# A change to a kernel

A Trainium2 kernel in Tile. Each change is traced through the code before it is run; then its result is given, and at the end why.

## The reference

~~~python
import numpy as np
import jax
import jax.numpy as jnp
def _softmax(x, axis=-1):
    return jax.nn.softmax(x, axis=axis)
def _gelu(x):
    return jax.nn.gelu(x, approximate=True)
def _silu(x):
    return jax.nn.silu(x)
def _sigmoid(x):
    return jax.nn.sigmoid(x)
def _layernorm(x, axis=-1, eps=1e-05):
    m = jnp.mean(x, axis=axis, keepdims=True)
    v = jnp.var(x, axis=axis, keepdims=True)
    return (x - m) / jnp.sqrt(v + eps)
def _scatter_add(tgt, idx, src, axis=0):
    return tgt.at[idx].add(src)
def _segment_sum(src, seg, n):
    return jax.ops.segment_sum(src, seg, n)
kernel_name = 'mk_prb_d1_jaxref_r4_eb16c9'
def setup_inputs(seed: int=0):
    np.random.seed(seed)
    _w = jnp.asarray
    def _L0_attn_setup():
        import jax, jax.numpy as jnp
        import numpy as np
        D_MODEL = 256
        STATE_DIM = 64
        BATCH = 4
        SEQ_LEN = 1024
        key = jax.random.key(seed)
        k_u, k_B, k_C = jax.random.split(key, 3)
        u = jax.random.normal(k_u, (BATCH, SEQ_LEN, D_MODEL), dtype=jnp.float32)
        log_lambda = jnp.linspace(2.94, 4.6, STATE_DIM, dtype=jnp.float32)
        B_w = jax.random.normal(k_B, (STATE_DIM, D_MODEL), dtype=jnp.float32) / np.sqrt(D_MODEL)
        C_w = jax.random.normal(k_C, (D_MODEL, STATE_DIM), dtype=jnp.float32) / np.sqrt(STATE_DIM)
        D = jnp.ones((D_MODEL,), dtype=jnp.float32)
        return {'u': u, 'log_lambda': log_lambda, 'B_w': B_w, 'C_w': C_w, 'D': D}
    _L0_attn_in = _L0_attn_setup()
    def _L0_ffn_setup():
        import jax, jax.numpy as jnp
        import numpy as np
        B, S, D, E, F = (4, 512, 256, 8, 1024)
        MIN_CAPACITY = 4
        def _make_waff():
            g = D // E
            scale = E / D
            w = np.zeros((E, D), np.float32)
            for i in range(E):
                w[i, i * g:(i + 1) * g] = scale
            return jnp.asarray(w)
        key = jax.random.key(seed)
        ks = jax.random.split(key, 6)
        inputs = jax.random.normal(ks[0], (B, S, D), dtype=jnp.float32)
        W1 = jax.random.normal(ks[1], (E, D, F), dtype=jnp.float32) * (1.0 / np.sqrt(D))
        b1 = jnp.zeros((E, F), dtype=jnp.float32)
        W2 = jax.random.normal(ks[2], (E, F, D), dtype=jnp.float32) * (1.0 / np.sqrt(F))
        b2 = jnp.zeros((E, D), dtype=jnp.float32)
        return {'inputs': inputs, 'waff': _make_waff(), 'W1': W1, 'b1': b1, 'W2': W2, 'b2': b2, 'affinity_threshold': jnp.float32(0.5)}
    _L0_ffn_in = _L0_ffn_setup()
    _d = {'L0_attn_u': _L0_attn_in['u'], 'L0_attn_log_lambda': _L0_attn_in['log_lambda'], 'L0_attn_B_w': _L0_attn_in['B_w'], 'L0_attn_C_w': _L0_attn_in['C_w'], 'L0_attn_D': _L0_attn_in['D'], 'L0_ffn_waff': _L0_ffn_in['waff'], 'L0_ffn_W1': _L0_ffn_in['W1'], 'L0_ffn_b1': _L0_ffn_in['b1'], 'L0_ffn_W2': _L0_ffn_in['W2'], 'L0_ffn_b2': _L0_ffn_in['b2'], 'L0_ffn_affinity_threshold': _L0_ffn_in['affinity_threshold']}
    _x0 = _d['L0_attn_u']
    _d['L0_attn_u'] = jax.random.normal(jax.random.fold_in(jax.random.key(seed), 1), (16, 512, 256), dtype=_x0.dtype)
    del _x0
    return _d
def reference(L0_attn_u, L0_attn_log_lambda, L0_attn_B_w, L0_attn_C_w, L0_attn_D, L0_ffn_waff, L0_ffn_W1, L0_ffn_b1, L0_ffn_W2, L0_ffn_b2, L0_ffn_affinity_threshold):
    def _L0_attn_ref(u, log_lambda, B_w, C_w, D):
        import jax, jax.numpy as jnp
        import numpy as np
        D_MODEL = 256
        STATE_DIM = 64
        BATCH = 4
        SEQ_LEN = 1024
        batch, seq_len, d = u.shape
        Bu = jnp.einsum('bld,nd->bln', u, B_w)
        lam = jax.nn.sigmoid(log_lambda)
        t = jnp.arange(seq_len, dtype=lam.dtype)
        kernel = lam[None, :] ** t[:, None]
        fft_len = 1
        while fft_len < 2 * seq_len:
            fft_len *= 2
        K_hat = jnp.fft.rfft(kernel, n=fft_len, axis=0)
        Bu_hat = jnp.fft.rfft(Bu, n=fft_len, axis=1)
        h_hat = K_hat[None, :, :] * Bu_hat
        h = jnp.fft.irfft(h_hat, n=fft_len, axis=1)[:, :seq_len, :]
        y = jnp.einsum('bln,dn->bld', h, C_w) + D * u
        return y
    def _L0_ffn_ref(inputs, waff, W1, b1, W2, b2, affinity_threshold):
        import jax, jax.numpy as jnp
        import numpy as np
        B, S, D, E, F = (4, 512, 256, 8, 1024)
        MIN_CAPACITY = 4
        def _make_waff():
            g = D // E
            scale = E / D
            w = np.zeros((E, D), np.float32)
            for i in range(E):
                w[i, i * g:(i + 1) * g] = scale
            return jnp.asarray(w)
        num = jnp.einsum('bsd,ed->bse', inputs, waff)
        x_norm = jnp.linalg.norm(inputs, axis=-1, keepdims=True)
        w_norm = jnp.linalg.norm(waff, axis=-1)
        aff = num / (x_norm * w_norm[None, None, :] + 1e-09)
        router_probs = jax.nn.softmax(aff, axis=-1)
        cap = jnp.floor(S * jax.nn.sigmoid(aff.mean() - affinity_threshold)).astype(jnp.int32)
        cap = jnp.minimum(jnp.maximum(cap, MIN_CAPACITY), S)
        tcr = jax.nn.one_hot(jnp.argmax(router_probs, axis=-1), E, dtype=inputs.dtype)
        order = jnp.argsort(-aff, axis=1)
        ranks = jnp.argsort(order, axis=1)
        ecr = (ranks < cap).astype(inputs.dtype)
        dispatch = tcr * ecr
        masks = jnp.moveaxis(dispatch, -1, 0)
        def body(acc, expert):
            W1e, b1e, W2e, b2e, me = expert
            xi = inputs * me[..., None]
            h = jax.nn.gelu(xi @ W1e + b1e, approximate=False)
            return (acc + (h @ W2e + b2e), None)
        out, _ = jax.lax.scan(body, jnp.zeros_like(inputs), (W1, b1, W2, b2, masks))
        return out
    x = L0_attn_u
    xn = _layernorm(x, axis=-1)
    x = x + _L0_attn_ref(xn, L0_attn_log_lambda, L0_attn_B_w, L0_attn_C_w, L0_attn_D) + _L0_ffn_ref(xn, L0_ffn_waff, L0_ffn_W1, L0_ffn_b1, L0_ffn_W2, L0_ffn_b2, L0_ffn_affinity_threshold)
    return x
_drawn_inputs = setup_inputs
def setup_inputs(seed=0):
    import zlib
    import numpy as np
    out = dict(_drawn_inputs(seed))
    spreads = {'L0_attn_D': (1.0, 0.2), 'L0_ffn_b1': (0.0, 0.302), 'L0_ffn_b2': (0.0, 0.1)}
    factors = {}
    for name, (base, spread) in spreads.items():
        noise = np.random.default_rng([zlib.crc32(name.encode()), seed]).standard_normal(out[name].shape)
        drawn = base * np.exp(spread * noise) if base else spread * noise
        out[name] = jnp.asarray(drawn.astype(out[name].dtype))
    for name, factor in factors.items():
        out[name] = (out[name] * factor).astype(out[name].dtype)
    return out
~~~

## The kernel

This version passes the check below. Parts that the changes do not touch are left out, as marked.

~~~python
from contextlib import ExitStack
import concourse.bass as bass
import concourse.tile as tile
from concourse import mybir
from concourse._compat import with_exitstack
from concourse.masks import make_identity
F32 = mybir.dt.float32
BF16 = mybir.dt.bfloat16
I32 = mybir.dt.int32
AF = mybir.ActivationFunctionType
ALU = mybir.AluOpType
AX = mybir.AxisListType
P = 128
B, S, D = 16, 512, 256
NS = 64
NE = 8
NF = 1024
NC = S // P
NT = B * NC
NTOK = B * S
ND = D // P
NFC = NF // P
HB = B // 2
HT = NT // 2
HTOK = NTOK // 2
PAIR = 2 * P
NP1 = 9
NP2 = (NTOK - NP1 * PAIR) // PAIR
NSING = NE
NG2 = NP2 + NSING
NHI1 = 2 * NP1
NHI2 = 2 * NP2 + NSING
WROW = ND * NF + NFC * D + NFC
NST = 4
ROW = NST + D
FAR = 16384.0
BIG = 8192.0
LN_EPS = 1e-5
# ... lines 39 to 57 left out
):
    nc = tc.nc
    PSUM = bass.MemoryType.PSUM
    dram = ctx.enter_context(tc.tile_pool(name="dram", bufs=1, space=bass.MemoryType.DRAM))
    row_d = dram.tile([NTOK, ROW], F32, name="row_d")
    z_d = dram.tile([NE, D], F32, name="z_d")
    x_rows = x.rearrange("b s d -> (b s) d")
    const = ctx.enter_context(tc.tile_pool(name="const", bufs=1))
    wpool = ctx.enter_context(tc.tile_pool(name="wpool", bufs=3))
    xsp = ctx.enter_context(tc.tile_pool(name="xs", bufs=3))
    hid = ctx.enter_context(tc.tile_pool(name="hid", bufs=2))
    held = ctx.enter_context(tc.tile_pool(name="held", bufs=NP1))
    ps_x = ctx.enter_context(tc.tile_pool(name="ps_x", bufs=1, space=PSUM))
    ps_h = ctx.enter_context(tc.tile_pool(name="ps_h", bufs=2, space=PSUM))
    ps_o = ctx.enter_context(tc.tile_pool(name="ps_o", bufs=1, space=PSUM))
    front_pools = ExitStack()
    fcon = front_pools.enter_context(tc.tile_pool(name="fcon", bufs=1))
    ident = const.tile([P, P], F32, name="ident")
    make_identity(nc, ident)
    ones = const.tile([P, P], F32, name="ones")
# ... lines 78 to 84 left out
    b2_sb = const.tile([NE, D], F32, name="b2_sb")
# ... lines 86 to 94 left out
    def iota(pattern, name, mult=0, base=0, dt=F32):
# ... lines 96 to 103 left out
    lam_all = fcon.tile([P, S], F32, name="lam_all")
# ... lines 105 to 109 left out
    with tc.tile_pool(name="ps_w", bufs=1, space=PSUM) as ps_w:
        pw = ps_w.tile([P, 2, NS + NE], F32, name="pw")
        for dc in range(ND):
            nc.tensor.matmul(out=pw[:, 0, :], lhsT=ones, rhs=wcat[:, dc, :], start=(dc == 0), stop=(dc == ND - 1))
        nc.vector.tensor_scalar(wmean, pw[:, 0, :], -1.0 / D, None, ALU.mult)
        for dc in range(ND):
            nc.vector.tensor_add(wide[:, 0, dc, 0 : NS + NE], wcat[:, dc, :], wmean)
            nc.vector.tensor_add(wide[:, 1, dc, NS : 2 * NS], wcat[:, dc, :NS], wmean[:, :NS])
            nc.vector.tensor_add(wide[:, 1, dc, 0:NE], wcat[:, dc, NS:], wmean[:, NS:])
        wsq = fcon.tile([P, ND, NE], F32, name="wsq")
        nc.vector.tensor_mul(wsq, wcat[:, :, NS:], wcat[:, :, NS:])
        for dc in range(ND):
            nc.tensor.matmul(out=pw[:, 1, :NE], lhsT=ones, rhs=wsq[:, dc, :], start=(dc == 0), stop=(dc == ND - 1))
        wss = const.tile([P, NE], F32, name="wss")
        nc.vector.tensor_copy(wss, pw[:, 1, :NE])
        wr = const.tile([P, NE], F32, name="wr")
        nc.scalar.activation(wn, wss, AF.Sqrt)
        nc.vector.tensor_scalar_max(wr, wn, 1e-30)
        nc.vector.reciprocal(wr, wr)
# ... lines 129 to 140 stand in the diff
    iota_hi = iota([[1, NHI2]], "iota_hi", dt=BF16)
    ones_b = const.tile([P, P], BF16, name="ones_b")
    nc.vector.tensor_copy(ones_b, ones)
    tri = const.tile([P, P], BF16, name="tri")
    nc.gpsimd.affine_select(
        out=tri, in_=ones_b, compare_op=ALU.is_gt, fill=0.0, base=0, pattern=[[1, P]], channel_multiplier=-1
    )
    vals = const.tile([P, 2, HT, 2], BF16, name="vals")
    u_i = iota([[1, NC]], "u_i", mult=NC, dt=I32)
    v_i = iota([[0, 1]], "v_i", mult=1, dt=I32)
    v_t = iota([[HB * 2, 2], [0, NC], [2, HB]], "v_t", base=1)
    v_f = const.tile([P, 1], F32, name="v_f")
# ... lines 153 to 156 left out
    for hf in range(2):
        nc.vector.tensor_copy(vals5[:, hf, :, :, 0], u_i.unsqueeze(2).to_broadcast([P, NC, HB]))
        nc.vector.tensor_scalar(vals5[:, hf, :, :, 1], v_t[:, hf, :, :], v_f, None, ALU.add)
    mvr = const.tile([P, B, NC, NST], F32, name="mvr")
    nc.gpsimd.memset(mvr, 0.0)
    numr = const.tile([P, S], F32, name="numr")
    aff = const.tile([P, 2, NC, HB, NE], F32, name="aff")
    disp = const.tile([P, 2, HT, NE], BF16, name="disp")
    rank = const.tile([P, 2, NE, HT], F32, name="rank")
    lo1 = const.tile([P, NT, P], BF16, name="lo1")
    pt1 = const.tile([P, HT, 2, NHI1], BF16, name="pt1")
    lo = const.tile([P, 2, HT], F32, name="lo")
    n1 = const.tile([P, NE], F32, name="n1")
    p1 = const.tile([P, NE], F32, name="p1")
    inv1 = const.tile([P, NHI1], I32, name="inv1")
    inv1n = const.tile([P, NHI1], I32, name="inv1n")
    inv_g = const.tile([P, NHI2], I32, name="inv_g")
    inv_s = const.tile([P, NHI2], I32, name="inv_s")
    gei1 = const.tile([P, NP1], I32, name="gei1")
    gei2 = const.tile([P, NG2], I32, name="gei2")
# ... lines 177 to 195 stand in the diff
            for dc in range(ND):
# ... lines 197 to 258 stand in the diff
            py = [ps_y.tile([P, 2, D], F32, name=f"py{h}") for h in range(2)]
            for k in range(2):
                c = 2 * c2 + k
                for h in range(2):
                    rows = slice(h * NS, (h + 1) * NS)
                    nc.tensor.matmul(
                        out=py[h][:, k, :], lhsT=hTc[rows, c, :], rhs=cw_sb[rows, :], start=True, stop=True
                    )
            for h in range(2):
                nc.scalar.copy(rows_out[h][:, 2 * c2 : 2 * c2 + 2, NST:], py[h])
        for h in range(2):
            b = 2 * q + h
            nc.scalar.dma_start(
                out=row_d[b * S : (b + 1) * S, :].rearrange("(p c) d -> p c d", p=P), in_=rows_out[h]
            )
    def urgent():
        return tc.high_priority()
    def small(pool, name, n=NE):
        return pool.tile([P, n], F32, name=name)
    def shifted(pool, name, v, add, bits):
        i = pool.tile([P, NE], I32, name=f"{name}_i")
        r = small(pool, name)
        nc.vector.tensor_scalar(i, v, float(add), None, ALU.add)
        nc.vector.tensor_single_scalar(i, i, bits, ALU.logical_shift_right)
        nc.vector.tensor_copy(r, i)
        return r
    def summed(pool, name, v):
        r = small(pool, name)
        nc.vector.tensor_tensor_scan(
# ... lines 288 to 294 stand in the diff
            return mvr[:, hf * HB : (hf + 1) * HB, :, k].rearrange("p b c -> p c b")
        q = rt.tile(shape, F32, name="q")
        nc.vector.tensor_mul(q, stat(1), stat(2))
        nc.vector.tensor_mul(q, q, stat(2))
# ... lines 299 to 304 stand in the diff
        nc.vector.tensor_add(xr, xr, xi)
        den = rt.tile(full, F32, name="den", tag="den")
        nc.vector.tensor_tensor(
            den,
            xr.rearrange("p c b -> p (c b)").unsqueeze(2).to_broadcast(full),
            wn.unsqueeze(1).to_broadcast(full),
            ALU.mult,
# ... lines 312 to 314 left out
        nc.vector.tensor_tensor(
            den.rearrange("p (c b) e -> p c b e", c=NC),
            den.rearrange("p (c b) e -> p c b e", c=NC),
            stat(2).unsqueeze(3).to_broadcast([P, NC, HB, NE]),
            ALU.mult,
        )
        pn = banks[0].tile([P, NC, HB * NE], F32, name="pn", tag=tags[0])
        rows = slice(hf * HB * NE, (hf + 1) * HB * NE)
        numc = numr.rearrange("k (p c) -> k c p", c=NC)
# ... lines 324 to 329 stand in the diff
        bneg = rt.tile(full, F32, name="bneg", tag="bneg")
        nc.vector.tensor_reduce(best, aff3, AX.X, ALU.max)
        e_neg3 = iota_e.unsqueeze(1).to_broadcast(full)
        nc.vector.tensor_tensor(bneg, aff3, best.unsqueeze(2).to_broadcast(full), ALU.is_equal)
        nc.vector.tensor_mul(bneg, bneg, e_neg3)
        nc.vector.tensor_reduce(best, bneg, AX.X, ALU.min)
        nc.vector.tensor_tensor(disp[:, hf], best.unsqueeze(2).to_broadcast(full), e_neg3, ALU.is_equal)
        by_e = disp[:, hf].rearrange("p t e -> p e t")
        pr = banks[1].tile([P, 2, NE, HT], F32, name="pp", tag=tags[1])
# ... lines 339 to 344 stand in the diff
            data0=ones_s[:, : NE * HT],
            data1=pr[:, 1].rearrange("p e t -> p (e t)"),
            initial=0.0,
            op0=ALU.mult,
            op1=ALU.add,
        )
        ex = rt.tile([P, NE, HT], F32, name="ex")
        nc.vector.tensor_sub(ex, run, pr[:, 1])
        first = small(rt, "first")
        count = small(rt, "count")
        nc.vector.tensor_copy(first, ex[:, :, 0])
        nc.vector.tensor_sub(count, run[:, :, HT - 1], first)
        return pr, ex, first, count
    def settle(hf, pr, ex, base):
        nc.vector.tensor_add(rank[:, hf], ex, pr[:, 0])
        nc.vector.tensor_tensor(
            rank[:, hf], rank[:, hf], base.unsqueeze(2).to_broadcast([P, NE, HT]), ALU.subtract
        )
    def experts_of(rt, tag, g_e, ge_i, ends):
        for g0, n, end in ends:
            ge = rt.tile([P, n, NE], F32, name=f"ge{tag}{g0}")
            nc.vector.tensor_tensor(
                ge,
                end.unsqueeze(1).to_broadcast([P, n, NE]),
                iota_g[:, :n].unsqueeze(2).to_broadcast([P, n, NE]),
                ALU.is_le,
            )
            nc.vector.tensor_reduce(g_e[:, g0 : g0 + n], ge, AX.X, ALU.add)
# ... lines 373 to 379 left out
        return hi
    def low_rows(hf, t0):
        nc.vector.tensor_tensor(
            lo1[:, hf * HT + t0 : hf * HT + t0 + CH, :],
            iota_lo.unsqueeze(1).to_broadcast([P, CH, P]),
# ... lines 385 to 392 stand in the diff
        room = small(rt, "room")
        before = small(rt, "before")
        nc.vector.tensor_sub(before, a_end, avail)
        nc.vector.tensor_scalar(room, before, -1.0, float(NP1), ALU.mult, ALU.add)
        nc.vector.scalar_tensor_tensor(out=p1, in0=room, scalar=0.0, in1=avail, op0=ALU.max, op1=ALU.min)
        g_e = small(rt, "g_e1", NP1)
        experts_of(rt, "a", g_e, gei1, ((0, NP1, a_end),))
# ... lines 400 to 403 left out
        settle(0, pr, ex, first)
# ... lines 405 to 407 left out
        nc.vector.tensor_tensor(far, rank[:, 0], lim.unsqueeze(2).to_broadcast(shape), ALU.is_ge)
        nc.vector.tensor_tensor(slot, rank[:, 0], off.unsqueeze(2).to_broadcast(shape), ALU.add)
# ... lines 410 to 424 left out
        for k in range(2):
            nc.vector.tensor_tensor(
                pt1[:, :, k, :], eq, vals[:, 0, :, k].unsqueeze(2).to_broadcast([P, HT, NHI1]), ALU.mult
            )
        pv = ps_o.tile([P, 2, NHI1], F32, name="pv1", tag="po")
        for t0 in range(0, HT, CH):
            low_rows(0, t0)
            with urgent():
# ... lines 433 to 438 left out
                        stop=(t == HT - 1),
                    )
        inv = small(rt, "inv1f", NHI1)
        nc.vector.tensor_scalar(inv, pv[:, 1, :], -1.0, 256.0, ALU.add, ALU.mult)
        nc.vector.tensor_tensor(inv, inv, pv[:, 0, :], ALU.add)
# ... lines 444 to 450 stand in the diff
        took = small(rt, "took")
        nc.vector.tensor_scalar_mul(took, p1, float(PAIR))
        left = small(rt, "left")
        nc.vector.tensor_add(left, n1, count)
        nc.vector.tensor_sub(left, left, took)
# ... lines 456 to 460 left out
        nc.vector.tensor_scalar(npf, p_0, -1.0, float(NP2), ALU.mult, ALU.add)
        nc.vector.scalar_tensor_tensor(out=npf, in0=npf, scalar=0.0, in1=np_e, op0=ALU.max, op1=ALU.min)
        rest = small(rt, "rest")
        nc.vector.scalar_tensor_tensor(
            out=rest, in0=npf, scalar=-float(PAIR), in1=left, op0=ALU.mult, op1=ALU.add
# ... lines 466 to 482 left out
        for hf in range(2):
# ... lines 484 to 529 left out
        nc.vector.tensor_scalar(inv, pv[:, 1, :], -1.0, 256.0, ALU.add, ALU.mult)
        nc.vector.tensor_add(inv, inv, pv[:, 0, :])
        nc.vector.tensor_scalar_max(inv_g, inv, 0.0)
        nc.vector.tensor_scalar(none, inv, 0.0, FAR, ALU.is_lt, ALU.mult)
        nc.vector.tensor_tensor(inv_s, inv, none, ALU.add)
    def bias_shares(zp):
        gb = zp.tile([P, NE * (NFC * NE + 1)], F32, name="gb")
        nc.vector.memset(gb, 0.0)
        nc.scalar.activation(
            gb.rearrange("p (e k) -> p e k", e=NE)[:, :, : NFC * NE].rearrange("p e (c m) -> p e c m", m=NE)[:, :, :, 0],
            b1_sb,
            AF.Gelu,
        )
        fold = zp.tile([P, NE], F32, name="fold")
        nc.vector.tensor_add(fold, ident[:, 0:NE], ident[:, 32 : 32 + NE])
        nc.vector.tensor_add(fold, fold, ident[:, 64 : 64 + NE])
# ... lines 546 to 578 stand in the diff
        )
# ... lines 580 to 588 stand in the diff
        return zb
    def turned(xn, n, px_pool):
        px = px_pool.tile([P, ND, PAIR], F32, name="px", tag="px")
        for dc in range(ND):
            for s in range(n):
                nc.tensor.transpose(px[:, dc, s * P : (s + 1) * P], xn[:, s, dc * P : (dc + 1) * P], ident)
# ... lines 595 to 601 stand in the diff
        b1s = ws[:, ND * NF + NFC * D :]
        hs = hid.tile([P, NFC, PAIR], F32, name="hs", tag="hs")
        for c2 in range(NFC // 2):
            ph = ps_h.tile([P, 2, PAIR], F32, name="ph", tag="ph")
            for k in range(2):
                c = 2 * c2 + k
                for dc in range(ND):
                    nc.tensor.matmul(
                        out=ph[:, k, :nt],
                        lhsT=w1s[:, dc * NF + c * P : dc * NF + (c + 1) * P],
                        rhs=xsT[:, dc, :nt],
                        start=(dc == 0),
                        stop=(dc == ND - 1),
                    )
# ... lines 616 to 623 stand in the diff
                nc.tensor.matmul(
                    out=po[:, s, :],
                    lhsT=hs[:, c, s * P : (s + 1) * P],
                    rhs=w2s[:, c * D : (c + 1) * D],
                    start=(c == 0),
                    stop=(c == NFC - 1),
                )
        return po
    def rows_of(src_x, src_row, inv, k0, n, stats_only=False):
        if stats_only:
            xs = xsp.tile([P, 2, D], F32, name="xs")
            yr = xsp.tile([P, 2, NST], F32, name="st")
        else:
            xs = fp.tile([P, 2, D], F32, name="sums", bufs=7)
            yr = fp.tile([P, 2, ROW], F32, name="yr", bufs=4)
        for s in range(n):
            gather(xs[:, s, :], src_x, inv[:, k0 + s : k0 + s + 1])
        for s in range(n):
            if stats_only:
                gather(
                    yr[:, s, :],
                    src_row.rearrange("t (k n) -> (t k) n", n=NST),
                    inv1n[:, k0 + s : k0 + s + 1],
                )
            else:
                gather(yr[:, s, :], src_row, inv[:, k0 + s : k0 + s + 1])
        return xs, yr
    def normal(xs, st, n):
        xn = xsp.tile([P, 2, D], F32, name="xn", bufs=2)
        for s in range(n):
            nc.vector.tensor_scalar(
                xn[:, s, :], xs[:, s, :], st[:, s, 0:1], st[:, s, 2:3], ALU.subtract, ALU.mult
            )
        return xn
    def rests(xs, yr, xn, n):
        v = fp.tile([P, 2, D], F32, name="v", tag="v")
        def over(t):
            return t.unsqueeze(1).to_broadcast([P, n, D])
        r = xs[:, :n, :]
        nc.vector.tensor_add(r, r, yr[:, :n, NST:])
        nc.vector.tensor_tensor(v[:, :n, :], xn[:, :n, :], over(d_sb), ALU.mult)
        nc.vector.tensor_add(r, r, v[:, :n, :])
        nc.vector.tensor_tensor(r, r, over(call), ALU.add)
    def finish(zb, y, r, inv, mslot, k0, n):
        v = fp.tile([P, 2, D], F32, name="w", tag="v")
        nc.vector.tensor_tensor(
            v[:, :n, :], y[:, :n, :], zb.unsqueeze(1).to_broadcast([P, n, D]), ALU.subtract
        )
        for s in range(n):
            nc.vector.scalar_tensor_tensor(
                out=r[:, s, :], in0=v[:, s, :], scalar=mslot[:, k0 + s : k0 + s + 1], in1=r[:, s, :],
                op0=ALU.mult, op1=ALU.add,
            )
            put = nc.gpsimd.indirect_dma_start(
                out=out,
                out_offset=bass.IndirectOffsetOnAxis(ap=inv[:, k0 + s : k0 + s + 1], axis=0),
                in_=r[:, s, :],
                in_offset=None,
                bounds_check=NTOK - 1,
                oob_is_err=False,
            )
            tc.declare_no_dep(put.ins, group="rows", reason="a token has one slot, and so one writer")
            tc.add_to_no_dep_group("rows", put.ins)
# ... lines 687 to 707 left out
    def capacity_mask(mk, pt2, ps):
# ... lines 709 to 721 left out
        nc.vector.tensor_scalar(junk, row, 0.0, None, ALU.is_ge, ALU.add, accum_out=cnt)
# ... lines 723 to 744 left out
        nc.vector.tensor_scalar(sel, row, least, None, ALU.is_gt, ALU.add, accum_out=cnt)
# ... lines 746 to 761 left out
        nc.vector.tensor_tensor(
# ... lines 763 to 765 left out
            ALU.mult,
        )
        mtok = mk.tile([P, NT], F32, name="mtok")
        nc.vector.tensor_reduce(mtok, own.rearrange("p h c (b e) -> p (h c b) e", e=NE), AX.X, ALU.add)
        for tag, pt, nt, nhi, mslot in (("1", pt1, HT, NHI1, mslot1), ("2", pt2, NT, NHI2, mslot2)):
            pk = ps.tile([P, nhi], F32, name=f"pk{tag}", tag="m")
            for t0 in range(0, nt, CH):
                ts = slice(t0, t0 + CH)
                mp = mk.tile([P, CH, nhi], BF16, name="mp", tag="mp", bufs=2)
                nc.vector.tensor_tensor(
                    mp, pt[:, ts, 1, :], mtok[:, ts].unsqueeze(2).to_broadcast([P, CH, nhi]), ALU.mult
                )
                with urgent():
                    for t in range(t0, t0 + CH):
                        nc.tensor.matmul(
# ... lines 781 to 807 stand in the diff
        tc.tile_pool(name="mk", bufs=1) as mk,
        tc.tile_pool(name="ps_f2", bufs=1, space=PSUM) as ps_f,
        tc.tile_pool(name="ps_x2", bufs=1, space=PSUM) as ps_x2,
# ... lines 811 to 818 stand in the diff
        nc.vector.tensor_copy(
# ... lines 820 to 881 stand in the diff
    from concourse.bass_utils import run_bass_kernel_spmd as _run
    def flat(name):
        return _np.asarray(inputs[name])
    w1 = flat("L0_ffn_W1").reshape(NE, ND, P, NF).transpose(0, 2, 1, 3).reshape(NE * P, ND * NF)
    w2 = flat("L0_ffn_W2").reshape(NE, NFC, P, D).transpose(0, 2, 1, 3).reshape(NE * P, NFC * D)
    b1 = flat("L0_ffn_b1").reshape(NE, NFC, P)
    u = flat("L0_attn_u")
    given = {
        "x": u,
        "xt": u.reshape(B // 2, 2, S, ND, P).transpose(0, 4, 1, 3, 2).reshape(B // 2, P, 2 * ND * S),
# ... lines 892 to 896 left out
        "w": _np.concatenate([w1, w2, b1.transpose(0, 2, 1).reshape(NE * P, NFC)], axis=1),
        "b1": b1.transpose(2, 0, 1).reshape(P, NE * NFC),
# ... lines 899 to 914 left out
~~~

## The check

Each version is built for the chip and then run in the instruction-level simulator with its race detector on. The run must end, and the outputs must be finite and agree with the reference within bounds. A version can fail by a data race, a semaphore race, a deadlock, NaN or inf, wrong values, a read of memory that it has not written, or a refusal by the build. The simulator fills memory that was never written with NaN and refuses most reads of bytes that still belong to an earlier tile. Tile gives a tile its slot at its first write; tiles of one tag take their slots in the order in which the code first writes them, while other ready work may be reordered; a deadlock over slots is found when the kernel is built. The race detector takes semaphore waits and drains, with what follows from them, as order. Queue order serves between TensorE's matmuls and transposes, except in the row-tile case below; on another engine it does not order a compute instruction's write after an earlier compute instruction's read, whatever the distance. It also counts as data races, when nothing orders them, two engines on one PSUM bank and 32-partition quadrant, reads included; two matmuls from different row tiles of one tiling mode into one bank and quadrant; and two Pool instructions in which different Q7 cores both read or both write the same 16 partitions, the cores being counted from each operand's start partition. A wait on an engine's compute instruction covers its earlier compute instructions. Most reads of SBUF or PSUM bytes last written under another tensor's name are refused, padding included.

## Change 1, to the kernel above

~~~diff
--- before.py
+++ after.py
@@ -129,12 +129,6 @@
         nc.vector.tensor_mul(wr, wr, wss)
         nc.vector.tensor_add(wn, wn, wr)
         nc.vector.tensor_scalar_mul(wn, wn, 0.25 * D**0.5)
-    mask8 = fcon.tile([2 * NC, NC], F32, name="mask8")
-    nc.vector.tensor_add(mask8, ident[: 2 * NC, 0:NC], ident[: 2 * NC, NC : 2 * NC])
-    sel2 = const.tile([2 * NC, 2], F32, name="sel2")
-    nc.vector.tensor_reduce(sel2, ident[: 2 * NC, : 2 * NC].rearrange("p (h c) -> p h c", h=2), AX.X, ALU.add)
-    sel8 = fcon.tile([2 * NC, 2, NS], F32, name="sel8")
-    nc.vector.tensor_copy(sel8, sel2.unsqueeze(2).to_broadcast([2 * NC, 2, NS]))
     iota_e = iota([[1, NE]], "iota_e", base=-NE)
     iota_g = iota([[1, NP2]], "iota_g")
     iota_lo = iota([[1, P]], "iota_lo", dt=BF16)
@@ -177,19 +171,18 @@
     mslot1 = const.tile([P, NHI1], F32, name="mslot1")
     mslot2 = const.tile([P, NHI2], F32, name="mslot2")
     call = const.tile([P, D], F32, name="call")
-    def load(q):
-        xt2 = fin.tile([P, 2, ND, S], F32, name="xt2", bufs=2)
+    NQ = B // 2
+    xts, x4s, burs, hTs, halfs, prss = {}, {}, {}, {}, {}, {}
+    def load(q, xt2=None, x4=None):
+        xt2 = xt2 or fin.tile([P, 2, ND, S], F32, name="xt2", bufs=2)
         nc.sync.dma_start(out=xt2, in_=xt[q].rearrange("p (h dc s) -> p h dc s", h=2, dc=ND))
-        x4s = []
+        xts[q] = xt2
         for h in range(2):
-            x4 = fin.tile([P, NC, D], F32, name="x4", bufs=4)
-            nc.sync.dma_start(out=x4, in_=x[2 * q + h].rearrange("(p c) d -> p c d", p=P))
-            x4s.append(x4)
-        return xt2, x4s
-    def front(q, loaded):
-        xt2, x4s = loaded
-        bs = slice(2 * q, 2 * q + 2)
-        bur = fin.tile([P, S], F32, name="bur", bufs=2)
+            t = x4[h] if x4 else fin.tile([P, NC, D], F32, name="x4", bufs=4)
+            nc.sync.dma_start(out=t, in_=x[2 * q + h].rearrange("(p c) d -> p c d", p=P))
+            x4s[q, h] = t
+    def project(q):
+        bur = burs[q] = held.tile([P, S], F32, name="bur", tag="y")
         for h in range(2):
             pb = ps_f.tile([P, S], F32, name="pb", tag="f")
             m = P if h else NS + NE
@@ -197,62 +190,65 @@
                 nc.tensor.matmul(
                     out=pb[:m, :],
                     lhsT=wide[:, h, dc, :m],
-                    rhs=xt2[:, h, dc, :],
+                    rhs=xts[q][:, h, dc, :],
                     start=(dc == 0),
                     stop=(dc == ND - 1),
                 )
             rows = slice(h * NS, (h + 1) * NS)
             nrow = (1 - h) * NS
-            nc.scalar.copy(bur[rows, :], pb[rows, :])
             npart = fin.tile([P, S], F32, name="npart", bufs=2)
             nc.scalar.copy(npart[nrow : nrow + NE, :], pb[nrow : nrow + NE, :])
             k = 2 * q + h
-            queue = nc.gpsimd if q < B // 4 else nc.scalar
+            queue = nc.gpsimd if q < NQ // 2 else nc.scalar
             queue.dma_start(out=numr[k * NE : (k + 1) * NE, :], in_=npart[nrow : nrow + NE, :])
+            nc.scalar.copy(bur[rows, :], pb[rows, :])
+    def moments(q):
         for h in range(2):
             st = fin.tile([P, NC, 6], F32, name="st", bufs=2)
             for c in range(NC):
-                nc.vector.bn_stats(out=st[:, c, :], in_=x4s[h][:, c, :])
+                nc.vector.bn_stats(out=st[:, c, :], in_=x4s[q, h][:, c, :])
             for c in range(NC):
                 nc.vector.bn_aggr(out=mvr[:, 2 * q + h, c, 0:2], in_=st[:, c, :])
-        var, rs = mvr[:, bs, :, 1], mvr[:, bs, :, 2]
+    def roots(q):
+        r2 = fin.tile([P, 2, NC], F32, name="r2", bufs=2)
         r0 = fin.tile([P, 2, NC], F32, name="r0", bufs=2)
+        nc.vector.tensor_scalar(
+            r2, mvr[:, 2 * q : 2 * q + 2, :, 1], 0.25, 0.25 * LN_EPS, ALU.mult, ALU.add
+        )
+        nc.scalar.activation(r0, r2, AF.Sqrt)
+        halfs[q] = r0, r2
+    def inverses(q):
+        r0, r2 = halfs[q]
+        rs = mvr[:, 2 * q : 2 * q + 2, :, 2]
         r1 = fin.tile([P, 2, NC], F32, name="r1", bufs=2)
-        r2 = fin.tile([P, 2, NC], F32, name="r2", bufs=2)
-        nc.vector.tensor_scalar(r2, var, 0.25, 0.25 * LN_EPS, ALU.mult, ALU.add)
-        nc.scalar.activation(r0, r2, AF.Sqrt)
         nc.vector.reciprocal(r1, r0)
         nc.vector.tensor_mul(r1, r1, r2)
         nc.vector.tensor_add(r1, r1, r0)
         nc.vector.reciprocal(rs, r1)
-        rsc = fin.tile([P, 2 * NC], F32, name="rsc", bufs=2)
-        nc.vector.tensor_copy(rsc.rearrange("p (h c) -> p h c", h=2), rs)
-        pr = ps_f.tile([2 * NC, P], F32, name="pr", tag="f")
-        nc.tensor.transpose(pr, rsc, ident)
-        rs8 = fin.tile([2 * NC, P, NC], F32, name="rs8", bufs=1)
-        nc.vector.tensor_tensor(
-            rs8,
-            pr.unsqueeze(2).to_broadcast([2 * NC, P, NC]),
-            mask8.unsqueeze(1).to_broadcast([2 * NC, P, NC]),
-            ALU.mult,
-        )
-        prs = ps_f.tile([P, S], F32, name="prs", tag="f")
-        nc.tensor.matmul(
-            out=prs,
-            lhsT=sel8.rearrange("k h n -> k (h n)"),
-            rhs=rs8.rearrange("k p c -> k (p c)"),
-            start=True,
-            stop=True,
-        )
-        nc.vector.tensor_mul(bur, bur, prs)
-        hT = fin.tile([P, S], F32, name="hT", bufs=2)
+    def scaled(q):
+        prs = ps_f.tile([P, NC, P], F32, name="prs", tag="f")
+        for c in range(NC):
+            for h in range(2):
+                nc.tensor.matmul(
+                    out=prs[h * NS : (h + 1) * NS, c, :],
+                    lhsT=mvr[:, 2 * q + h, c, 2:3].to_broadcast([P, NS]),
+                    rhs=ident,
+                    start=True,
+                    stop=True,
+                )
+        prss[q] = prs
+    def recur(q):
+        bur = burs[q].rearrange("n (p c) -> n c p", c=NC)
+        nc.vector.tensor_mul(bur, bur, prss[q])
+        hT = hTs[q] = fin.tile([P, S], F32, name="hT", bufs=2)
         nc.vector.tensor_tensor_scan(
-            out=hT, data0=lam_all, data1=bur, initial=0.0, op0=ALU.mult, op1=ALU.add
-        )
-        hTc = hT.rearrange("n (p c) -> n c p", c=NC)
+            out=hT, data0=lam_all, data1=burs[q], initial=0.0, op0=ALU.mult, op1=ALU.add
+        )
+    def outputs(q):
+        hTc = hTs[q].rearrange("n (p c) -> n c p", c=NC)
         rows_out = []
         for h in range(2):
-            yr = fin.tile([P, NC, ROW], F32, name="yrow", bufs=2)
+            yr = fin.tile([P, NC, ROW], F32, name="yrow", bufs=4)
             nc.scalar.copy(yr[:, :, 0:NST], mvr[:, 2 * q + h, :, :])
             rows_out.append(yr)
         for c2 in range(NC // 2):
@@ -288,7 +284,7 @@
             out=r, data0=ones_s[:, :NE], data1=v, initial=0.0, op0=ALU.mult, op1=ALU.add
         )
         return r
-    def ranks(hf, rt, banks, tags):
+    def ranks(hf, rt, banks, tags, meanwhile=(None, None, None)):
         shape = [P, NC, HB]
         full = [P, HT, NE]
         def stat(k):
@@ -299,6 +295,8 @@
         xr = rt.tile(shape, F32, name="xr")
         xi = rt.tile(shape, F32, name="xi")
         nc.scalar.activation(xr, q, AF.Sqrt)
+        if meanwhile[0]:
+            meanwhile[0]()
         nc.vector.tensor_scalar_max(xi, xr, 1e-30)
         nc.vector.reciprocal(xi, xi)
         nc.vector.tensor_mul(xi, xi, q)
@@ -324,6 +322,8 @@
         with urgent():
             for c in range(NC):
                 nc.tensor.transpose(pn[:, c, :], numc[rows, c, :], ident[rows, rows])
+        if meanwhile[1]:
+            meanwhile[1]()
         aff3 = aff[:, hf].rearrange("p c b e -> p (c b) e")
         nc.vector.tensor_tensor(aff3, den, pn.rearrange("p c (b e) -> p (c b) e", e=NE), ALU.mult)
         best = rt.tile([P, HT], F32, name="best")
@@ -339,6 +339,8 @@
         with urgent():
             nc.tensor.matmul(out=pr[:, 1], lhsT=ones_b, rhs=by_e, start=True, stop=True)
             nc.tensor.matmul(out=pr[:, 0], lhsT=tri, rhs=by_e, start=True, stop=True)
+        if meanwhile[2]:
+            meanwhile[2]()
         run = rt.tile([P, NE, HT], F32, name="run")
         nc.vector.tensor_tensor_scan(
             out=run.rearrange("p e t -> p (e t)"),
@@ -385,8 +387,8 @@
             lo[:, hf, t0 : t0 + CH].unsqueeze(2).to_broadcast([P, CH, P]),
             ALU.is_equal,
         )
-    def first_routing(rt):
-        pr, ex, first, count = ranks(0, rt, (ps_h, ps_h), ("ph", "ph"))
+    def first_routing(rt, meanwhile):
+        pr, ex, first, count = ranks(0, rt, (ps_h, ps_h), ("ph", "ph"), meanwhile)
         nc.vector.tensor_copy(n1, count)
         avail = shifted(rt, "avail", count, 0, 8)
         a_end = summed(rt, "a_end", avail)
@@ -444,7 +446,7 @@
         nc.vector.tensor_copy(inv1, inv)
         return nc.vector.tensor_scalar_mul(inv1n, inv, float(ROW // NST))
     def second_routing(rt, pt2, ps):
-        pr, ex, first, count = ranks(1, rt, (ps_f, ps), ("f", "m"))
+        pr, ex, first, count = ranks(1, rt, (ps, ps), ("m", "m"))
         base = small(rt, "base2")
         nc.vector.tensor_sub(base, first, n1)
         settle(1, pr, ex, base)
@@ -546,33 +548,38 @@
         crow = zp.tile([P, D], F32, name="crow")
         nc.vector.memset(crow, 0.0)
         pz = ps_f.tile([P, 2, D], F32, name="pz", tag="f")
-        for e in range(NE):
-            for c in range(NFC):
-                i = e * NFC + c
-                if c % 4 == 0:
-                    w2s = zp.tile([P, 4, D], F32, name="w2s", bufs=2)
-                    k = ND * NF + c * D
-                    nc.sync.dma_start(
-                        out=w2s, in_=w[e * P : (e + 1) * P, k : k + 4 * D].rearrange("p (c d) -> p c d", c=4)
-                    )
-                j = i % 3
+        w2 = {}
+        def load_w2(i):
+            e, c = divmod(4 * i, NFC)
+            w2[i] = zp.tile([P, 4, D], F32, name="w2s", bufs=2)
+            k = ND * NF + c * D
+            nc.sync.dma_start(
+                out=w2[i], in_=w[e * P : (e + 1) * P, k : k + 4 * D].rearrange("p (c d) -> p c d", c=4)
+            )
+        def products(i):
+            for c in range(4):
+                m = 4 * i + c
+                j = m % 3
+                e = m // NFC
                 nc.tensor.matmul(
                     out=pz[32 * j : 32 * j + NE, 0, :],
-                    lhsT=gb[:, i * NE : (i + 1) * NE],
-                    rhs=w2s[:, c % 4, :],
-                    start=(i < 3),
-                    stop=(i >= NE * NFC - 3),
+                    lhsT=gb[:, m * NE + 0 : (m + 1) * NE],
+                    rhs=w2[i][:, c, :],
+                    start=(m < 3),
+                    stop=(m >= NE * NFC - 3),
                 )
-        for j in range(3):
-            nc.scalar.copy(crow[32 * j : 32 * j + NE, :], pz[32 * j : 32 * j + NE, 0, :])
-        pca = ps_f.tile([P, 2, D], F32, name="pca", tag="f")
-        nc.tensor.matmul(out=pca[:, 0, :], lhsT=ones, rhs=crow, start=True, stop=False)
-        nc.tensor.matmul(out=pca[:, 0, :], lhsT=ones[:NE, :], rhs=b2_sb, start=False, stop=True)
-        nc.tensor.matmul(out=pca[:NE, 1, :], lhsT=fold, rhs=crow, start=True, stop=True)
-        nc.scalar.copy(call, pca[:, 0, :])
-        z8 = zp.tile([NE, D], F32, name="z8")
-        nc.scalar.copy(z8, pca[:NE, 1, :])
-        nc.scalar.dma_start(out=z_d, in_=z8)
+        def shares():
+            for j in range(3):
+                nc.scalar.copy(crow[32 * j : 32 * j + NE, :], pz[32 * j : 32 * j + NE, 0, :])
+            pca = ps_f.tile([P, 2, D], F32, name="pca", tag="f")
+            nc.tensor.matmul(out=pca[:, 0, :], lhsT=ones, rhs=crow, start=True, stop=False)
+            nc.tensor.matmul(out=pca[:, 0, :], lhsT=ones[:NE, :], rhs=b2_sb, start=False, stop=True)
+            nc.tensor.matmul(out=pca[:NE, 1, :], lhsT=fold, rhs=crow, start=True, stop=True)
+            nc.scalar.copy(call, pca[:, 0, :])
+            z8 = zp.tile([NE, D], F32, name="z8")
+            nc.scalar.copy(z8, pca[:NE, 1, :])
+            nc.scalar.dma_start(out=z_d, in_=z8)
+        return load_w2, products, shares
     def gather(t, src, idx):
         nc.gpsimd.indirect_dma_start(
             out=t, out_offset=None, in_=src, in_offset=bass.IndirectOffsetOnAxis(ap=idx, axis=0)
@@ -580,9 +587,9 @@
     def expert(g, gei):
         return nc.sync.value_load(gei[0:1, g : g + 1], min_val=0, max_val=NE - 1)
     def weights(e):
-        ws = wpool.tile([P, WROW], F32, name="ws")
-        start = nc.sync.dma_start(out=ws, in_=w[bass.ds(e * P, P), :])
-        return ws, start.ins
+        ws = wpool.tile([P, WROW], F32, name="ws", tag="ws")
+        nc.sync.dma_start(out=ws, in_=w[bass.ds(e * P, P), :])
+        return ws
     def bias_row(e):
         zb = fp.tile([P, D], F32, name="zb", bufs=3)
         nc.sync.dma_start(out=zb, in_=z_d[bass.ds(e, 1), :].to_broadcast([P, D]))
@@ -595,7 +602,7 @@
         xsT = hid.tile([P, ND, PAIR], F32, name="xsT")
         nc.vector.tensor_copy(xsT[:, :, : n * P], px[:, :, : n * P])
         return xsT
-    def hidden(ws, xsT, n, po_pool, between=None):
+    def hidden(ws, xsT, n, po_pool, between):
         nt = n * P
         w1s = ws[:, : ND * NF]
         w2s = ws[:, ND * NF : ND * NF + NFC * D]
@@ -616,8 +623,7 @@
             for k in range(2):
                 c = 2 * c2 + k
                 nc.scalar.activation(hs[:, c, :nt], ph[:, k, :nt], AF.Gelu, bias=b1s[:, c : c + 1])
-            if c2 == NFC // 4 and between is not None:
-                between()
+            between(c2)
         po = po_pool.tile([P, 2, D], F32, name="po", tag="po")
         for s in range(n):
             for c in range(NFC):
@@ -781,27 +787,71 @@
                             out=pk, lhsT=lo1[:, t, :], rhs=mp[:, t - t0, :], start=(t == 0), stop=(t == nt - 1)
                         )
             nc.vector.tensor_single_scalar(mslot, pk, 0.0, ALU.is_gt)
-    held_y = []
-    def first_group(g, ws):
-        rows = rows_of(x_rows, row_d[:HTOK, :], inv1, 2 * g, 2, stats_only=True)
-        po = hidden(ws, turned(normal(*rows, 2), 2, ps_x), 2, ps_o)
-        y = held.tile([P, 2, D], F32, name="y")
-        nc.scalar.copy(y, po)
-        held_y.append(y)
-    NQ = B // 2
+    PE, DVE, ACT, POOL, SP = (e.engine for e in (nc.tensor, nc.vector, nc.scalar, nc.gpsimd, nc.sync))
+    wss = {}
+    rows = {}
+    def fetch1(g):
+        wss[g] = weights(expert(g, gei1))
+    def gather1(g):
+        if g < NP1:
+            rows[g] = rows_of(x_rows, row_d[:HTOK, :], inv1, 2 * g, 2, stats_only=True)
+    HQ = NQ // 2
     with front_pools:
         fin = front_pools.enter_context(tc.tile_pool(name="fin", bufs=2))
         rt1 = front_pools.enter_context(tc.tile_pool(name="rt1", bufs=1))
         ps_f = front_pools.enter_context(tc.tile_pool(name="ps_f", bufs=2, space=PSUM))
         ps_y = front_pools.enter_context(tc.tile_pool(name="ps_y", bufs=1, space=PSUM))
-        for q in range(NQ // 2):
-            front(q, load(q))
-        loaded = [load(q) for q in range(NQ // 2, NQ // 2 + 2)]
-        routed = first_routing(rt1).ins
-        ahead = [weights(expert(g, gei1)) for g in range(3)]
-        for q in range(NQ // 2, NQ):
-            with tc.issue_after(ahead[-1][1]), tc.issue_after(routed):
-                front(q, loaded[q - NQ // 2] if q < NQ // 2 + 2 else load(q))
+        with tc.manual_schedule(engines={PE, DVE, ACT, POOL, SP}):
+            for q in range(HQ + 2):
+                load(q)
+            x_late = wpool.tile([P, WROW], F32, name="x_late", tag="ws")
+            late = [
+                dict(
+                    xt2=hid.tile([P, 2, ND, S], F32, name="xt_late", tag="hs"),
+                    x4=[
+                        x_late[:, k * NC * D : (k + 1) * NC * D].rearrange("p (c d) -> p c d", c=NC)
+                        for k in (2 * j, 2 * j + 1)
+                    ],
+                )
+                for j in range(2)
+            ]
+            load(HQ + 2, **late[0])
+            for q in range(HQ):
+                project(q)
+                moments(q)
+                roots(q)
+                if q > 0:
+                    scaled(q - 1)
+                    recur(q - 1)
+                inverses(q)
+                if q > 1:
+                    outputs(q - 2)
+            def meanwhile_roots():
+                scaled(HQ - 1)
+            def meanwhile_products():
+                outputs(HQ - 2)
+                project(HQ)
+            def meanwhile_ranks():
+                recur(HQ - 1)
+                outputs(HQ - 1)
+                project(HQ + 1)
+            routed = first_routing(rt1, (meanwhile_roots, meanwhile_products, meanwhile_ranks)).ins
+            fetch1(0)
+            load(HQ + 3, **late[1])
+            fetch1(1)
+            gather1(0)
+            gather1(1)
+            gather1(2)
+        with tc.issue_after(routed):
+            for q in range(HQ, NQ):
+                if q > HQ + 1:
+                    project(q)
+                moments(q)
+                roots(q)
+                inverses(q)
+                scaled(q)
+                recur(q)
+                outputs(q)
     with (
         tc.tile_pool(name="fp", bufs=2) as fp,
         tc.tile_pool(name="pt", bufs=1) as ptp,
@@ -811,8 +861,6 @@
         tc.tile_pool(name="ps_o2", bufs=1, space=PSUM) as ps_o2,
         tc.tile_pool(name="ps_m", bufs=1, space=PSUM) as ps_m,
     ):
-        for g in range(NP1):
-            first_group(g, (ahead[g] if g < len(ahead) else weights(expert(g, gei1)))[0])
         pt2 = ptp.tile([P, NT, 2, NHI2], BF16, name="pt2")
         second_routing(mk, pt2, ps_m)
         affc = mk.tile([P, NC, P], F32, name="affc", tag="affc")
@@ -820,62 +868,87 @@
             affc.rearrange("p c (h k) -> p h c k", h=2), aff.rearrange("p h c b e -> p h c (b e)")
         )
         capacity_mask(mk, pt2, ps_m)
-        with urgent():
-            bias_shares(mk)
-        order = []
+        load_w2, products, shares = bias_shares(mk)
+        order = list(range(NP1))
         for g in range(NP2):
-            order.append(g)
+            order.append(NP1 + g)
             if g % 3 == 1:
-                order.append(NP2 + g // 3)
-        assert len(order) == NG2
-        span = [(2 * g, 2) if g < NP2 else (NP2 + g, 1) for g in order]
-        rows, xns, xsTs, zbs, wss = {}, {}, {}, {}, {}
+                order.append(NP1 + NP2 + g // 3)
+        steps = NP1 + NG2
+        assert len(order) == steps
+        xns, xsTs, zbs = {}, {}, {}
+        def span(i):
+            g = order[i] - NP1
+            return (2 * i, 2) if g < 0 else (2 * g, 2) if g < NP2 else (NP2 + g, 1)
         def gathered(i):
-            if i < NG2:
-                rows[i] = rows_of(x_rows, row_d, inv_g, *span[i])
+            if i < NP1:
+                gather1(i)
+            elif i < steps:
+                rows[i] = rows_of(x_rows, row_d, inv_g, *span(i))
         def summed_up(i):
-            if i < NG2:
-                xns[i] = normal(*rows[i], span[i][1])
-                rests(*rows[i], xns[i], span[i][1])
+            if i < steps:
+                n = span(i)[1]
+                with urgent():
+                    xns[i] = normal(*rows[i], n)
+                if i >= NP1:
+                    rests(*rows[i], xns[i], n)
         def turn(i):
-            if i < NG2:
-                xsTs[i] = turned(xns[i], span[i][1], (ps_x, ps_x2)[i % 2])
+            if i < steps:
+                with urgent():
+                    xsTs[i] = turned(xns[i], span(i)[1], (ps_x, ps_x2)[i % 2])
         def fetched(i):
-            if i < NG2:
-                e = expert(order[i], gei2)
-                wss[i] = weights(e)[0]
+            if i < NP1:
+                fetch1(i)
+            elif i < steps:
+                e = expert(order[i] - NP1, gei2)
+                wss[i] = weights(e)
                 zbs[i] = bias_row(e)
         AHEAD = 4
-        with tc.manual_schedule(engines={nc.tensor.engine, nc.vector.engine, nc.gpsimd.engine, nc.sync.engine}):
-            for i in range(AHEAD):
-                gathered(i)
-            fetched(0)
-            fetched(1)
+        FIRST = 3
+        pieces = list(range(NE * NFC // 4))
+        held_y = {}
+        waiting = None
+        done = 0
+        with tc.manual_schedule(engines={PE, DVE, POOL, SP}):
             summed_up(0)
             turn(0)
             summed_up(1)
-            done = 0
-            late = None
-            for i in range(NG2):
+            for i in range(steps):
                 fetched(i + 2)
-                if i > 0:
-                    finish(zbs[i - 1], po, rows[i - 1][0], inv_s, mslot2, *span[i - 1])
-                gathered(i + AHEAD)
-                n = span[i][1]
-                def between():
-                    turn(i + 1)
-                po = hidden(wss[i], xsTs[i], n, (ps_o, ps_o2)[i % 2], between)
+                if i > NP1:
+                    finish(zbs[i - 1], po, rows[i - 1][0], inv_s, mslot2, *span(i - 1))
+                if i + 3 < NP1:
+                    gathered(i + 3)
+                elif i + 3 == NP1:
+                    for k in range(AHEAD):
+                        gathered(NP1 + k)
+                elif i >= NP1:
+                    gathered(i + AHEAD)
+                now = [pieces.pop(0) for _ in range(3) if pieces] if FIRST <= i < NP1 else []
+                for k in now:
+                    load_w2(k)
+                def between(c2):
+                    if c2 == NFC // 4:
+                        turn(i + 1)
+                    if c2 < len(now):
+                        products(now[c2])
+                po = hidden(wss[i], xsTs[i], span(i)[1], (ps_o, ps_o2)[i % 2], between)
+                if now and not pieces:
+                    shares()
+                if i < NP1:
+                    held_y[i] = held.tile([P, 2, D], F32, name="y", tag="y")
+                    nc.scalar.copy(held_y[i], po)
                 summed_up(i + 2)
-                if late is not None:
-                    zb, rows1 = late
+                if waiting is not None:
+                    zb, rows1 = waiting
                     rests(*rows1, normal(*rows1, 2), 2)
                     finish(zb, held_y[done], rows1[0], inv1, mslot1, 2 * done, 2)
                     done += 1
-                    late = None
-                elif i % 3 == 1 and done < NP1:
-                    late = (bias_row(expert(done, gei1)), rows_of(x_rows, row_d, inv1, 2 * done, 2))
-            finish(zbs[NG2 - 1], po, rows[NG2 - 1][0], inv_s, mslot2, *span[NG2 - 1])
-        assert done == NP1 and late is None
+                    waiting = None
+                elif i > NP1 and (i - NP1) % 3 == 1 and done < NP1:
+                    waiting = (bias_row(expert(done, gei1)), rows_of(x_rows, row_d, inv1, 2 * done, 2))
+            finish(zbs[steps - 1], po, rows[steps - 1][0], inv_s, mslot2, *span(steps - 1))
+        assert done == NP1 and waiting is None and not pieces
 def kernel(**inputs):
     import concourse.bacc as _bacc
     import numpy as _np
~~~

### Trace

1. The diff in order, without judgement.
 - `mask8`, `sel2`, `sel8` are removed.
 - `front` splits into `project`, `moments`, `roots`, `inverses`, `scaled`, `recur`, `outputs`. `bur` moves to `held` tag "y", and `prs` becomes `[P, NC, P]` in `ps_f` tag "f". `yrow` gets 4 buffers.
 - `ranks` takes `meanwhile` callbacks. `second_routing` uses `(ps, ps)` with tags ("m", "m").
 - `bias_shares` returns `load_w2, products, shares`. The last of these writes `call` and `z_d`.
 - `hidden` calls `between(c2)` on each trip.
 - The front runs in a manual schedule, with late loads in wpool tag "ws" and hid tag "hs".
 - First groups join the main loop, so steps = NP1 + NG2. `fetched`, `gathered` and the bias pieces are interleaved.

2. The new `scaled`. `lhsT=mvr[:, 2 * q + h, c, 2:3].to_broadcast([P, NS])` has K=128 and M=64, and the rhs is `ident`. Row n of the result at column j is the inverse root of partition j, the same for every n. The output is partitions 0:64 or 64:128, columns c*128.., and the whole tile is 4*128*4 = 2048 bytes, one bank. Does each start=True damage the other c? It clears bits and not data, as the Trainium skill's PSUM page states, and nothing accumulates. `recur` views `bur` as "n c p" with token p*NC+c, which matches `prs[n, c, p]`. The values hold.

3. Held tag "y": 9 slots. `bur` is [P, 512] and `y` is [P, 2, 256], both 2048 bytes. Both halves of `bur` are copied from `pb`, by `rows` = 0:64 and 64:128, before `recur`. Eight burs come first, then nine ys. Each bur dies at its scan, so all nine ys find slots. Every y is written whole by `nc.scalar.copy(held_y[i], po)`.

4. Front loads: HQ = 4. SP order is load 0..5, then 6. xt2 has 2 slots, so load(2) waits for `project(0)`; load(4) waits for project(2), load(5) for project(3). x4 has 4 slots, two per load, and frees at `moments`. None of these depends on a later SP instruction. load(6) uses `xt_late` slot 1 of tag "hs" (2*2*512 = 2048 elements, equal to NFC*PAIR = 2048) and part 0 of `x_late`. load(7) uses parts 2 and 3, elements 2048..4095 of 4104. `fetch1(0)` and `fetch1(1)` take the other two of the three "ws" slots. `fetch1(2)` comes at i=0 and waits for the moments of q=6, 7, which precede it and need no ws2. No cycle.

5. PSUM tag "f" in the front, 2 slots. `scaled(3)` holds one until `recur(3)`. `project(4)` comes between and needs two `pb` tiles. Could PE block? pb h=0 takes the free slot and the ACT copies free it. Even if the second pb waited for `recur(3)`, that DVE work follows the `disp` instructions and does not need the `pr` matmul behind it. It ends either way.

6. Banks: front 1+2+1+2+2 = 8; later 4 + ps_f2, ps_x2, ps_o2, ps_m = 8. In second routing `pn` and `pp` share the single "m" slot. `pn` is last read by the `aff3` multiply, before `pr` is first written. Sequential, so it closes.

7. Bias pieces: NE*NFC//4 = 64//4 = 16 pieces. `products(i)` writes `pz[32*j ...]` with m from 0 to 63. start holds for m<3, one per quadrant, and stop for m>=61. `pz` stays in `ps_f2` tag "f" until the crow copies, then `pca` takes the slot. The arithmetic matches the old loop.

8. When do the pieces finish? `now` pops up to three when `FIRST <= i < NP1`, that is i=3..8. Popped after i=3: 3; i=4: 6; i=5: 9; i=6: 12; i=7: 15; i=8: the last one. So `if now and not pieces: shares()` fires at i=8, after `hidden(wss[8], ...)`.

9. Who reads what `shares` writes? `call` is read by `rests`. `summed_up(i + 2)` runs `rests` only for i+2 >= 9, so first at i=7. The line is `nc.vector.tensor_tensor(r, r, over(call), ALU.add)`, inside `summed_up(9)` at the end of trip i=7. `call` is written by `nc.scalar.copy(call, pca[:, 0, :])` in `shares` at i=8. Before that the only printed mention is its `const.tile` line, so this is a read in code order before the first write.

10. The other output of `shares`, `z_d`. At the head of trip i=7, `fetched(i + 2)` is fetched(9). With 9 not below NP1=9 it takes the branch with `zbs[i] = bias_row(e)`, whose DMA is `nc.sync.dma_start(out=zb, in_=z_d[bass.ds(e, 1), :].to_broadcast([P, D]))`. The one printed write, `nc.scalar.dma_start(out=z_d, in_=z8)`, comes at trip 8. Trip 8 also begins with fetched(10), another read of `z_d` before it.

11. Could scheduling turn this round? Dependencies follow the order of the code, so the later writes wait for these reads as write-after-read. SP and DVE are in the manual schedule and keep code order. ACT is not in that set, but its writes come after in the trace and are ordered behind the reads. Could an omitted line write `call` or `z_d` first? The old code wrote both only inside `bias_shares`, and those lines are all in the diff; nothing printed initialises them.

12. First groups: trips 0..8 gather with `stats_only`, xs has 3 slots, and gathered(i+3) reuses the slot of i after `normal(i)`. At i=6 four groups 9..12 are gathered, matching yr's 4 slots; gathered(13) at i=9 follows summed_up(9) at i=7. fetched(i+2) with three "ws" slots waits only for hidden(i-1). No cycle appears here.

13. Weighing. The layout changes, slots and banks hold on the printed lines. Certain on every schedule is that trip 7 reads `z_d` and then `call` before trip 8 writes them. NaN would reach the outputs through `finish` and `rests` if the read itself were let through, but the first thing met should be the read of memory never written. A builder refusal of a tile read before its first write is the lesser possibility. Forecast: failure by an unwritten read.

Verdict before the run: it reads memory that it has not written, or goes out of bounds (chance of passing: 3 in 100).

### Result

The version produced NaN or inf.

~~~text
NonfiniteError: z_d_58 has 32768 nan elements, 100%
~~~

## Trying a fix

Step 10 found it, and step 9 the same slip for `call`: `fetched(9)` at trip 7 precedes `shares()` at trip 8. The message's 32768 NaN elements, 100%, are that `z_d` row broadcast to `[P, D]`, 128*256. With both readers left at trip 7, a repair must end `shares()` by trip 6.

~~~diff
--- before.py
+++ after.py
@@ -905,5 +905,5 @@
                 zbs[i] = bias_row(e)
         AHEAD = 4
-        FIRST = 3
+        FIRST = 1
         pieces = list(range(NE * NFC // 4))
         held_y = {}
~~~

Trips 1 to 6 take 3, 3, 3, 3, 3 and 1 of the 16 pieces, so `shares()` is traced at trip 6, before `fetched(9)` and `summed_up(9)` at trip 7. Trips 7 and 8 have empty `now`, so it runs once. No tile is added; the third `w2s` load still waits only for the trip's first `products`. The remaining risk is a fault in trips 7 onward, which the first run never finished. Chance of passing: 87 in 100.

The patched version passed the check.

The pass confirms the order: `shares` now precedes both first readers at trip 7; the patched version was not run on a chip. The patch cures the fault: the reads now wait for the writes, as their values require. It gives up the later start of the pieces, while all six trips stay interleaved. At three pieces per trip, `FIRST = 2` would reach only 15 of 16 by trip 6; a larger `range(3)` is another place to mend (with `FIRST = 3`, `range(4)` takes 16 by trip 6).

## Why change 1 failed

The rule, from the check's text, is that never-written memory holds NaN. A read that stands in the code before the first write is not made to wait for that write; the write waits for the read.

In the starting kernel the whole of `bias_shares` stood before the loop, so `z_d` and `call` were written first. A chip would be harmed: by the code, `finish` subtracts whatever `z_d` held before, and `rests` adds an unwritten `call`.

The trace in hindsight. Steps 8 to 11 decided it: the piece count, the two reads at trip 7, and the order that no scheduling turns round. The unwritten read surfaced as NaN, the form that step 13 held back with "if the read itself were let through".

Four side statements are false or too wide. Step 1 says that the front runs in a manual schedule: only its first half does, with all eight loads, `project(HQ)` and `project(HQ + 1)`; the rest runs under `tc.issue_after(routed)`, outside it. Step 12 says that trips 0..8 gather with `stats_only`: groups 0 to 2 are gathered before the loop and groups 3 to 8 in trips 0 to 5. Step 4 says "part 0 of `x_late`": load(6) uses parts 0 and 1, elements 0..2047. Step 12 also says "waits only for hidden(i-1)": at i=0 there is no such trip, and fetched(2) waits for the readers of `x_late`, as step 4 itself says.

The patched version, which keeps the slots, banks and `scaled` arithmetic, passed, so the conclusions of steps 2 to 7 on them stand.

To carry over. When a producer is cut into pieces and spread over loop trips, count the trip on which its last piece completes and compare it with the earliest reader of each output, prefetches included, here `fetched(i + 2)` and `summed_up(i + 2)`.
